# A change to a kernel

A Trainium2 kernel in raw Bass. Each change is traced through the code before it is run; then its result is given, and at the end why.

## The inputs

The reference program's inputs, by name, type and shape:

~~~text
x: float32 [625, 1024]
src: int32 [20000]
dst: int32 [20000]
edge_type_2: int32 [20000]
L0_gnn_ln_weight: float32 [1024]
L0_gnn_W_rel: float32 [2, 1024, 286]
L0_gnn_W_root: float32 [1024, 286]
L0_gnn_conv_bias: float32 [286]
L0_gnn_wo_weight: float32 [286, 1024]
L0_ffn_rW: float32 [1024, 8]
L0_ffn_rb: float32 [8]
L0_ffn_W1: float32 [8, 1024, 256]
L0_ffn_b1: float32 [8, 256]
L0_ffn_W2: float32 [8, 256, 1024]
L0_ffn_b2: float32 [8, 1024]
L0_ffn_sW1: float32 [2, 1024, 256]
L0_ffn_sb1: float32 [2, 256]
L0_ffn_sW2: float32 [2, 256, 1024]
L0_ffn_sb2: float32 [2, 1024]
~~~

## The kernel

This version passes the check below. Parts that the changes do not touch are left out, as marked.

~~~python
import concourse.bass as bass
from concourse import mybir
from contextlib import ExitStack
F32 = mybir.dt.float32
F32R = mybir.dt.float32r
F16 = mybir.dt.float16
I32 = mybir.dt.int32
U32 = mybir.dt.uint32
ALU = mybir.AluOpType
ACT = mybir.ActivationFunctionType
AX = mybir.AxisListType
class Tally:
    def __init__(self, sem):
        self.sem, self.n, self.off = sem, 0, 0
    def mark(self, ins):
        ins.then_inc(self.sem, 1)
        self.n += 1
        return self.n + self.off
    def now(self):
        return self.n + self.off
def window_regs(eng, win, NW, at, G):
    first = eng.value_load(win[0:1, bass.ds(at, 1)], min_val=0, max_val=G - 1)
    number = eng.value_load(win[0:1, bass.ds(NW + at, 1)], min_val=1, max_val=G)
    before = eng.value_load(win[0:1, bass.ds(2 * NW + at, 1)], min_val=0, max_val=NW * G)
    return first, number, before
def program(nc, x, src, dst, rel, ln_w, w_rel, w_root, conv_b, wo, rw, rb, w1, b1, w2, b2, sw1, sb1, sw2, sb2, out):
    N, D = x.shape
    E = src.shape[0]
    R, _, F = w_rel.shape
    NE, _, HID = w1.shape
    NS = sw1.shape[0]
    NX = NE + NS
    P = 128
    T = -(-N // P)
    rows = [min(P, N - t * P) for t in range(T)]
    KD = D // P
    KH = HID // P
    NP = 628
    NL = NP // 2
    CE = 125
    CG = 4
    EG = CG * CE
    G = E // EG
    assert G * EG == E
    KEYS = R * N
    WK = 126
    WD = WK // R
    NW = -(-KEYS // WK)
    ND = NW * WD
    NSRC = N + 1
    NSL = NSRC // 2
    FK = 96
    KF = -(-F // FK)
    frows = [min(FK, F - k * FK) for k in range(KF)]
    DH = D // 2
    ctx = ExitStack()
    with ctx:
        def sb(name, shape, dt=F32):
            return ctx.enter_context(nc.sbuf_tensor(name, shape, dt))
        def sem(name):
            return ctx.enter_context(nc.semaphore(name))
        xt = sb("xt", [P, 2, KD, NP], F32R)
        y_acc = sb("y_acc", [P, T, D])
        ident = sb("ident", [P, P])
        W_REL, W_ROOT, W_O = R * KD * F, KD * F, KF * D
        UNIT = KD * HID
        assert UNIT == KH * D
        arena_r = sb("arena_r", [P, 8 * UNIT + 4 * KH * NP], F32R)
        at = 0
        def cut(n):
            nonlocal at
            at += n
            return arena_r[:, at - n:at]
        rel_hl = [cut(W_REL).rearrange("p (r k f) -> p r k f", r=R, k=KD) for _ in range(2)]
# ... lines 75 to 78 left out
        at = 0
# ... lines 80 to 88 left out
        a_t = big[:, 0:T * R * ND].rearrange("p (s r d) -> p s r d", s=T, r=R)
        wb = big[:, 0:NX * NP].rearrange("p (e n) -> p e n", e=NX)
        SLOT = KD * F
        raw = sb("raw", [P, 2 * SLOT])
        slot = [raw[:, i * SLOT:(i + 1) * SLOT] for i in range(2)]
        h_rel = raw[:, 0:T * R * F].rearrange("p (t r f) -> p t r f", t=T, r=R)
        cnt_sb = [raw[0:WK, 2 * SLOT - (u + 1) * NSRC:2 * SLOT - u * NSRC] for u in range(2)]
        assert T * R * F + 2 * NSRC <= 2 * SLOT
        work = sb("work", [P, 2 * D])
        src_i = work[0:G, 0:EG].bitcast(I32)
        key_f = work[0:G, EG:2 * EG]
        src_f = work[0:G, 2 * EG:3 * EG]
        key_hot = [work[0:CE, c * (WK // 2):(c + 1) * (WK // 2)].bitcast(F16) for c in range(CG)]
        hot_at = CG * WK // 2
        src_hot = [work[0:CE, hot_at + c * NSL:hot_at + (c + 1) * NSL].bitcast(F16) for c in range(CG)]
# ... lines 104 to 107 left out
        iota = late[:, 0:NW * WK // 2].bitcast(F16)
        b2_sb = late[0:NX, :]
        mid = sb("mid", [P, 3 * F])
        z_sb, m_sb, e_sb = (mid[:, i * F:(i + 1) * F] for i in range(3))
        w_t = mid[0:NX, 0:NP]
        key_t = mid[0:CE, 0:CG * G].rearrange("p (j g) -> p j g", j=CG)
        src_t = mid[0:CE, CG * G:2 * CG * G].rearrange("p (j g) -> p j g", j=CG)
        diag = mid[0:WK, 2 * CG * G:2 * CG * G + WK]
# ... lines 116 to 123 left out
        b1_t = sb("b1_t", [P, NX * KH])
# ... lines 125 to 127 left out
        rstd = sb("rstd", [P, T])
        minus_half = sb("minus_half", [P, 1])
        rstd_1 = sb("rstd_1", [P, T])
        nmr = sb("nmr", [P, T])
# ... lines 132 to 140 left out
        win = sb("win", [1, 3 * NW], I32)
        cnt = sb("cnt", [WK, 2])
        inv = sb("inv", [WK, 2])
# ... lines 144 to 153 left out
        w_sb = sb("w_sb", [P, T, NX])
        ps = [ctx.enter_context(nc.psum_tensor(f"ps{i}", [P, 2, 512], F32)) for i in range(4)]
        def ps_rows(n):
            return ps[n % 2 if n < T else 1][:, :, :].rearrange("p a (b c) -> p (a b) c", c=P)
# ... lines 158 to 162 left out
        s_b2 = sem("s_b2")
        s_raw = [sem(f"s_raw{i}") for i in range(2)]
        s_const = sem("s_const")
        s_hi = sem("s_hi")
        s_lo = sem("s_lo")
        s_v = sem("s_v")
# ... lines 169 to 172 left out
        s_rt = sem("s_rt")
        s_win = sem("s_win")
# ... lines 175 to 179 left out
        s_xh = sem("s_xh")
# ... lines 181 to 183 left out
        s_xlo = sem("s_xlo")
        s_hot = [sem(f"s_hot{u}") for u in range(2)]
        s_used = [sem(f"s_used{u}") for u in range(2)]
        s_c = sem("s_c")
        s_cs = sem("s_cs")
        s_dgc = sem("s_dgc")
        s_dg = sem("s_dg")
        s_ct = sem("s_ct")
        s_at = sem("s_at")
        s_h = sem("s_h")
        s_hs = sem("s_hs")
        s_agg = sem("s_agg")
        s_m = sem("s_m")
# ... lines 197 to 200 left out
        s_ylo = sem("s_ylo")
# ... lines 202 to 205 left out
        s_b1t = sem("s_b1t")
        s_bt = sem("s_bt")
# ... lines 208 to 211 left out
        s_gd = sem("s_gd")
        s_ge = sem("s_ge")
        s_w = sem("s_w")
        s_wt = sem("s_wt")
        s_wts = sem("s_wts")
# ... lines 217 to 219 left out
        f_g = sem("f_g")
# ... lines 221 to 226 left out
        NG = 5
        NPAIR = NX // 2
        NRP = NE // 2
        def unit(pair, u):
            return NG + 4 * pair + u
        def w_slot(u):
            return (NG + u) % 2
# ... lines 234 to 236 left out
            def load_x(t):
                sp.dma_start(y_acc[0:rows[t], t, :], x[t * P:t * P + rows[t], :]).then_inc(s_x[t], 16)
            def raw_free(n):
                if not isinstance(n, int) or n >= 2:
                    sp.wait_ge(s_lo, n - 1)
# ... lines 242 to 264 left out
            def load_pair(w1s, w2s, pair):
                for u in range(4):
                    raw_free(unit(pair, u))
                    s = w_slot(u)
                    if u < 2:
                        sp.dma_start(slot[s][:, 0:UNIT].rearrange("p (k n) -> p k n", k=KD),
                                     w1s(u)).then_inc(s_raw[s], 16)
                    else:
                        sp.dma_start(slot[s][:, 0:UNIT].rearrange("p (k n) -> p k n", k=KH),
                                     w2s(u - 2)).then_inc(s_raw[s], 16)
# ... lines 275 to 285 left out
        N_CONST = 14
        def kf2(v, n):
            return v.rearrange("p (k n) -> p k n", k=n)
        gnn_units = [(kf2(slot[0], KD), rel_hl[0][:, 0], rel_hl[1][:, 0]),
                     (kf2(slot[1], KD), rel_hl[0][:, 1], rel_hl[1][:, 1]),
                     (kf2(slot[0], KD), root_hl[0], root_hl[1]),
                     (kf2(slot[1][0:FK, 0:2 * D], 2), wo_hl[0][0:FK, 0:2], wo_hl[1][0:FK, 0:2]),
                     (slot[0][0:frows[2], 0:D], wo_hl[0][0:frows[2], 2], wo_hl[1][0:frows[2], 2])]
        @block.gpsimd
        def _(pool):
# ... lines 296 to 320 left out
            own = Tally(s_p)
            pool.wait_ge(s_const, N_CONST)
            def row_scale(t, n):
                r = rows[t]
                pool.wait_ge(s_mv, n + 1)
                own.mark(pool.tensor_scalar(rstd[0:r, t:t + 1], mv[0:r, t, 1:2], 1.0, 1e-5, ALU.mult, ALU.add))
                pool.wait_ge(s_p, own.n)
                own.mark(pool.tensor_tensor(rstd[0:r, t:t + 1], rstd[0:r, t:t + 1], minus_half[0:r, :], ALU.pow))
                pool.wait_ge(s_p, own.n)
                own.mark(pool.tensor_scalar(rstd_1[0:r, t:t + 1], rstd[0:r, t:t + 1], 1.0, 1.0, ALU.mult, ALU.add))
                pool.tensor_scalar(nmr[0:r, t:t + 1], mv[0:r, t, 0:1], rstd[0:r, t:t + 1], -1.0,
                                   ALU.mult, ALU.mult).then_inc(s_ln, 1)
            row_scale(0, 0)
            for t in range(T):
                r = rows[t]
                if t + 1 < T:
                    row_scale(t + 1, t + 1)
                pool.wait_ge(s_h0, t + 1)
                own.mark(pool.tensor_scalar(rms[0:r, t:t + 1], sumsq[0:r, t:t + 1], 1.0 / D, 1e-6,
                                            ALU.mult, ALU.add))
                pool.wait_ge(s_p, own.n)
                pool.tensor_tensor(rms[0:r, t:t + 1], rms[0:r, t:t + 1], minus_half[0:r, :],
                                   ALU.pow).then_inc(s_rms, 1)
            for n, (raw_v, hi_v, lo_v) in enumerate(gnn_units):
                pool.wait_ge(s_hi, n + 1)
                pool.tensor_tensor(lo_v, raw_v, hi_v.bitcast(F32), ALU.subtract).then_inc(s_lo, 1)
            for t in range(T):
                row_scale(t, T + t)
        def unit_views(u):
            raw_v = slot[w_slot(u)][:, 0:UNIT]
            if u < 2:
                return [kf2(raw_v, KD)] + [w[:, u] for w in w1_hl]
            return [kf2(raw_v, KH)] + [w[:, u - 2] for w in w2_hl]
        def block_of(b):
            return b // 2, b % 2
        @block.scalar
        def _(act):
            v = Tally(s_a)
            for to, frm in ((dst_i, dst), (rel_i, rel), (src_i, src)):
                act.dma_start(to, frm.rearrange("(p e) -> p e", e=EG)).then_inc(s_edge, 16)
            act.dma_start(b1_rows[0:NE * KH, :], b1.rearrange("e (m p) -> (e m) p", p=P)).then_inc(s_b1, 16)
            act.dma_start(b1_rows[NE * KH:NX * KH, :], sb1.rearrange("e (m p) -> (e m) p", p=P)).then_inc(s_b1, 16)
            def split_rows(t, n):
                act.wait_ge(s_xr, n + 1)
                act.activation(xt[:, 0, :, t * P:t * P + rows[t]],
                               ps_rows(n)[:, :, 0:rows[t]], ACT.Copy).then_inc(s_xhi, 1)
            for s in range(T + 1):
                if s < T:
                    t, r = s, rows[s]
                    act.wait_ge(s_ln, t + 1)
# ... lines 371 to 375 left out
                    act.wait_ge(s_a, v.n)
                    act.activation(xn[t % 2][0:r, :], h0[t % 2][0:r, :], ACT.Square,
                                   accum_out=sumsq[0:r, t:t + 1]).then_inc(s_h0, 1)
                    act.activation(y_acc[0:r, t, :], y_acc[0:r, t, :], ACT.Identity,
                                   bias=nmr[0:r, t:t + 1], scale=rstd_1[0:r, t:t + 1]).then_inc(s_xh, 1)
                if s >= 1:
                    split_rows(s - 1, s - 1)
            for n, (raw_v, hi_v, lo_v) in enumerate(gnn_units):
                act.wait_ge(s_raw[n % 2], 16 * (n // 2 + 1))
                act.activation(hi_v, raw_v, ACT.Copy).then_inc(s_hi, 1)
            act.wait_ge(s_small, 32)
            act.activation(rw_hl[:, :, 0, :], rw_sb[:, :, :], ACT.Copy).then_inc(s_rw, 1)
            act.wait_ge(s_bt, 1)
            act.activation(b1_t[:, :], ps[2][:, 1, 0:NX * KH], ACT.Copy).then_inc(s_b1t, 1)
            act.activation(ident_r[:, :], ident[:, :], ACT.Copy).then_inc(s_b1t, 1)
            act.wait_ge(s_n, T)
            act.wait_ge(s_lo, NG)
            def window_out(w):
                act.wait_ge(s_ct, w + 2)
                act.activation(a_t[:, 0:T - 1, :, w * WD:(w + 1) * WD],
                               ps[2][:, 0, 0:(T - 1) * WK].rearrange("p (s d r) -> p s r d", s=T - 1, r=R),
                               ACT.Copy)
                act.activation(a_t[0:rows[-1], T - 1, :, w * WD:(w + 1) * WD],
                               ps[2][0:rows[-1], 1, 0:WK].rearrange("p (d r) -> p r d", r=R),
                               ACT.Copy).then_inc(s_at, 1)
            for i in range(NW // 2):
                for u in range(2):
                    w = 2 * i + u
                    act.wait_ge(s_c, w + 1)
                    act.wait_ge(s_ct, 2 * i + 1)
                    act.activation(cnt_sb[u].rearrange("p (a n) -> p a n", a=2), ps[u][0:WK, :, 0:NSL], ACT.Copy,
                                   accum_out=cnt[:, u:u + 1]).then_inc(s_cs, 1)
                window_out(2 * i)
                act.wait_ge(s_h, i + 1)
                act.activation(h_rel[0:rows[i], i], ps[3][0:rows[i], :, 0:F], ACT.Copy).then_inc(s_hs, 1)
                window_out(2 * i + 1)
            for s in range(T + 4):
                if s < T:
                    r = rows[s]
                    act.wait_ge(s_m, s + 1)
                    act.activation(e_sb[0:r, :], m_sb[0:r, :], ACT.Exp).then_inc(s_e, 1)
                t = s - 1
# ... lines 418 to 436 left out
            def split_hi(pair, u):
                n = unit(pair, u)
                raw_v, hi_v, _ = unit_views(u)
                act.wait_ge(s_raw[w_slot(u)], 16 * ((n - w_slot(u)) // 2 + 1) if isinstance(pair, int)
                            else 16 * ((NG + u - w_slot(u)) // 2 + 1) + 32 * pair)
                if u < 2:
                    act.wait_ge(f_h, 2 * KH * pair)
                else:
                    act.wait_ge(f_y, 2 * T * pair)
                act.activation(hi_v, raw_v, ACT.Copy).then_inc(s_hi, 1)
            def hidden(pair, q, first_expert):
                hq = 2 * KH * pair + q
                act.wait_ge(f_h, hq + 1)
                act.wait_ge(f_lo, hq - 1) if not isinstance(hq, int) or hq >= 1 else None
                e = first_expert + q // KH
                col = b1_t[:, bass.ds(e * KH + q % KH, 1)] if not isinstance(e, int) else \
                    b1_t[:, e * KH + q % KH:e * KH + q % KH + 1]
                act.activation(g_sb[q % 2].rearrange("p (a n) -> p a n", a=2), ps[q % 2][:, :, 0:NL],
                               ACT.Gelu, bias=col).then_inc(f_g, 1)
            def hidden_hi(pair, q):
                hq = 2 * KH * pair + q
                act.wait_ge(f_m, hq + 1)
                act.wait_ge(f_y, 2 * T * pair)
                act.activation(ht_hl[0][:, q, :], g_sb[q % 2], ACT.Copy).then_inc(f_hi, 1)
# ... lines 461 to 483 left out
            def wb_copy(e):
                act.wait_ge(s_wb, e + 1)
                act.activation(wb[:, e, 0:N + 1], ps[2 + e % 2][:, :, :].rearrange("p a n -> p (a n)")[:, 0:N + 1],
                               ACT.Copy).then_inc(s_wbs, 1)
# ... lines 488 to 494 left out
        def _(dve):
            v = Tally(s_v)
            def step(ins):
                v.mark(ins)
                dve.wait_ge(s_v, v.n)
# ... lines 500 to 507 left out
            def stats(t, n, ready, value):
                r = rows[t]
                dve.wait_ge(ready, value)
                for h in range(2):
                    v.mark(dve.bn_stats(st[0:r, h, :], y_acc[0:r, t, h * 512:(h + 1) * 512]))
                dve.wait_ge(s_v, v.n)
                dve.bn_aggr(mv[0:r, t, :], st[0:r, :, :]).then_inc(s_mv, 1)
                dve.wait_ge(s_mv, n + 1)
            def split_rows_lo(t, n):
                dve.wait_ge(s_xhi, n + 1)
                cols = slice(t * P, t * P + rows[t])
                dve.tensor_tensor(xt[:, 1, :, cols], ps_rows(n)[:, :, 0:rows[t]],
                                  xt[:, 0, :, cols].bitcast(F32), ALU.subtract).then_inc(s_xlo, 1)
            def ranges():
                dve.wait_ge(s_kt, 1)
                dve.tensor_copy(key_t, ps[2][0:CE, 0, 0:CG * G].rearrange("p (j g) -> p j g", j=CG))
                step(dve.tensor_copy(src_t, ps[2][0:CE, 0, CG * G:2 * CG * G].rearrange("p (j g) -> p j g", j=CG)))
                kmin, kmax = ps[3][0:NW, 0, 0:G], ps[3][0:NW, 0, G:2 * G]
                step(dve.tensor_scalar(act_a, kmax, first_key[:, :], None, ALU.is_ge))
                step(dve.scalar_tensor_tensor(act_a, kmin, last_key[:, :], act_a, ALU.is_le, ALU.mult))
                step(dve.tensor_tensor(act_b, act_a, down, ALU.mult))
                step(dve.tensor_tensor(act_a, act_a, up, ALU.mult))
                step(dve.tensor_reduce(rng[:, 0:1], act_b, AX.X, ALU.max))
                step(dve.tensor_reduce(rng[:, 1:2], act_a, AX.X, ALU.max))
                step(dve.tensor_scalar(rng[:, 2:3], rng[:, 0:1], -1.0, float(G), ALU.mult, ALU.add))
                step(dve.tensor_scalar(rng[:, 2:3], rng[:, 2:3], float(G - 1), None, ALU.min))
                step(dve.tensor_tensor(rng[:, 3:4], rng[:, 1:2], rng[:, 2:3], ALU.subtract))
                dve.tensor_scalar(rng[:, 3:4], rng[:, 3:4], 1.0, None, ALU.max).then_inc(s_rng, 1)
            for s in range(T + 2):
# ... lines 537 to 539 left out
                if 0 <= t < T:
# ... lines 541 to 544 left out
                    dve.scalar_tensor_tensor(xn[t % 2][0:r, :], h0[t % 2][0:r, :], rms[0:r, t:t + 1],
                                             lnw_row[0:r, :], ALU.mult, ALU.mult).then_inc(s_n, 1)
                t = s - 2
                if 0 <= t < T:
                    split_rows_lo(t, t)
                if s == 0:
                    ranges()
            dve.wait_ge(s_rt, 1)
            dve.tensor_copy(win[:, :], ps[3][0:1, 1, 0:3 * NW]).then_inc(s_win, 1)
            dve.wait_ge(s_win, 1)
            with dve.Fori(0, NW // 2) as i:
                for u in range(2):
                    first, number, before = window_regs(dve, win, NW, 2 * i + u, G)
                    with dve.Fori(0, number) as j:
                        group = nc.s_assert_within(
                            first + j, 0, G - 1, skip_runtime_bounds_check_because=
                            "first + number is the end of the window's range, at most G whatever the keys are")
                        for h in range(2):
                            dve.wait_ge(s_used[h], before + j + 1)
                            for c in (2 * h, 2 * h + 1):
                                dve.tensor_scalar(key_hot[c], iota[0:CE, bass.ds(2 * WK * i + WK * u, WK)],
                                                  key_t[:, c, bass.ds(group, 1)], None, ALU.is_equal)
                                ins = dve.tensor_scalar(src_hot[c], iota[0:CE, 0:NSRC],
                                                        src_t[:, c, bass.ds(group, 1)], None, ALU.is_equal)
                            ins.then_inc(s_hot[h], 1)
                for u in range(2):
                    dve.wait_ge(s_cs, 2 * i + u + 1)
                    dve.wait_ge(s_ct, 2 * i + u + 1)
                    base = 2 * (2 * i + u)
                    dve.tensor_scalar(cnt[:, u:u + 1], cnt[:, u:u + 1], 1.0, None, ALU.max).then_inc(s_dgc, 1)
                    dve.wait_ge(s_dgc, base + 1)
                    dve.reciprocal(inv[:, u:u + 1], cnt[:, u:u + 1]).then_inc(s_dgc, 1)
                    dve.wait_ge(s_dgc, base + 2)
                    dve.tensor_scalar(diag, ident[0:WK, 0:WK], inv[:, u:u + 1], None,
                                      ALU.mult).then_inc(s_dg, 1)
            dve.wait_ge(s_rw, 1)
            dve.tensor_tensor(rw_hl[:, :, 1, :], rw_sb[:, :, :], rw_hl[:, :, 0, :].bitcast(F32),
                              ALU.subtract).then_inc(s_rw, 1)
            for s in range(T + 5):
                if s < T:
# ... lines 585 to 588 left out
                    step(dve.tensor_tensor(z_sb[0:r, :], ps[2 + s % 2][0:r, 0, 0:F], bias_row[0:r, :], ALU.add))
                    dve.tensor_scalar(m_sb[0:r, :], z_sb[0:r, :], 0.0, None, ALU.min).then_inc(s_m, 1)
                    step(dve.tensor_scalar(z_sb[0:r, :], z_sb[0:r, :], 0.0, None, ALU.max))
                    dve.wait_ge(s_e, s + 1)
# ... lines 593 to 613 left out
            def split_lo(pair, u):
                raw_v, hi_v, lo_v = unit_views(u)
                dve.wait_ge(s_hi, unit(pair, u) + 1)
                dve.tensor_tensor(lo_v, raw_v, hi_v.bitcast(F32), ALU.subtract).then_inc(s_lo, 1)
# ... lines 618 to 648 left out
            def hidden_scale(pair, q, e):
                hq = 2 * KH * pair + q
                dve.wait_ge(f_g, hq + 1)
                if e is None:
                    dve.tensor_scalar(g_sb[q % 2], g_sb[q % 2], 1.0 / NS, None, ALU.mult).then_inc(f_m, 1)
                else:
                    row = wb[:, bass.ds(e + q // KH, 1), :].rearrange("p a n -> p (a n)") \
                        if not isinstance(e, int) else wb[:, e + q // KH, :]
                    dve.tensor_tensor(g_sb[q % 2], g_sb[q % 2], row, ALU.mult).then_inc(f_m, 1)
            def hidden_lo(pair, q):
                hq = 2 * KH * pair + q
                dve.wait_ge(f_hi, hq + 1)
                dve.tensor_tensor(ht_hl[1][:, q, :], g_sb[q % 2], ht_hl[0][:, q, :].bitcast(F32),
                                  ALU.subtract).then_inc(f_lo, 1)
            def add_block(pair, b):
                t, h = block_of(b)
                n = 2 * T * pair + b
                dve.wait_ge(f_y, n + 1)
                dve.wait_ge(f_acc, n - 2 * T + 1) if not isinstance(pair, int) or pair > 0 else None
                dve.tensor_tensor(y_acc[0:rows[t], t, h * DH:(h + 1) * DH], y_acc[0:rows[t], t, h * DH:(h + 1) * DH],
                                  ps[2 + b % 4 // 2][0:rows[t], b % 2, :], ALU.add).then_inc(f_acc, 1)
            def pair_dve(pair, e, last):
# ... lines 671 to 681 left out
                    hidden_lo(pair, q)
                if e is None:
                    dve.wait_ge(s_wt, 1)
                    dve.tensor_copy(w_t[:, 0:N], ps[2][0:NX, :, :].rearrange("p a n -> p (a n)")[:, 0:N]) \
                       .then_inc(s_wts, 1)
                for b in range(2 * T):
                    add_block(pair, b)
# ... lines 689 to 699 left out
        def _(pe):
            def hilo(out_ap, parts, start=True, stop=True):
                n = 3 * len(parts)
                k = 0
                for (lh, ll), (rh, rl) in parts:
                    for a, b in ((lh, rh), (lh, rl), (ll, rh)):
                        ins = pe.matmul(out_ap, a, b, start=start and k == 0, stop=stop and k == n - 1)
                        k += 1
                return ins
            for primed in (*s_used, s_ct):
                pe.sem_inc(primed, 1)
            pe.wait_ge(s_const, N_CONST)
            pe.wait_ge(s_kf, 1)
            for n, v in enumerate((key_f, src_f)):
# ... lines 714 to 720 left out
            pe.wait_ge(s_b1, 32)
            pe.transpose(ps[2][:, 1, 0:NX * KH], b1_rows[:, :], ident[0:NX * KH, 0:NX * KH]).then_inc(s_bt, 1)
            def rows_t(source, ready, t, n):
                pe.wait_ge(ready, t + 1)
                if n >= 2:
                    pe.wait_ge(s_xlo, n - 1 if n < T else n)
                for k in range(KD):
                    ins = pe.transpose(ps_rows(n)[:, k, 0:rows[t]], source[t % 2][0:rows[t], k * P:(k + 1) * P],
                                       ident[0:rows[t], 0:rows[t]])
                ins.then_inc(s_xr, 1)
# ... lines 731 to 733 left out
            pe.matmul(ps[3][0:1, 1, 0:NW], rng[:, 2:3], ident[0:NW, 0:NW], start=True, stop=True)
            pe.matmul(ps[3][0:1, 1, NW:2 * NW], rng[:, 3:4], ident[0:NW, 0:NW], start=True, stop=True)
            pe.matmul(ps[3][0:1, 1, 2 * NW:3 * NW], rng[:, 3:4], tri[:, :], start=True, stop=True).then_inc(s_rt, 1)
            for t in range(2, T):
                rows_t(xn, s_n, t, t)
            pe.wait_ge(s_b1t, 1)
            pe.wait_ge(s_win, 1)
            pe.wait_ge(s_xlo, T)
            def window_counts(w):
                first, number, before = window_regs(pe, win, NW, w, G)
                u = w % 2
                if w >= 2:
                    pe.wait_ge(s_cs, w - 1)
                for a in range(2):
                    pe.matmul(ps[u][0:WK, a, 0:NSL], zeros[:, 0:WK], zeros[:, 0:NSL],
                              start=True, stop=False)
                with pe.Fori(0, number) as j:
                    for h in range(2):
                        pe.wait_ge(s_hot[h], before + j + 1)
                        for c in (2 * h, 2 * h + 1):
                            for a in range(2):
                                ins = pe.matmul(ps[u][0:WK, a, 0:NSL], key_hot[c],
                                                src_hot[c][:, a * NSL:(a + 1) * NSL], start=False, stop=False)
                        ins.then_inc(s_used[h], 1)
                for a in range(2):
                    ins = pe.matmul(ps[u][0:WK, a, 0:NSL], zeros[:, 0:WK], zeros[:, 0:NSL],
                                    start=False, stop=True)
                ins.then_inc(s_c, 1)
            def window_transpose(w):
                pe.wait_ge(s_dg, w + 1)
                if w >= 1:
                    pe.wait_ge(s_at, w)
                for s in range(T):
                    ins = pe.matmul(ps[2][0:rows[s], s // 4, (s % 4) * WK:(s % 4 + 1) * WK],
                                    cnt_sb[w % 2][:, s * P:s * P + rows[s]], diag, start=True, stop=True)
                ins.then_inc(s_ct, 1)
            def project(t, r):
                cols = slice(t * P, t * P + rows[t])
                return hilo(ps[3][0:rows[t], r, 0:F],
                            [((xt[:, 0, k, cols], xt[:, 1, k, cols]), (rel_hl[0][:, r, k], rel_hl[1][:, r, k]))
                             for k in range(KD)])
            for i in range(NW // 2):
                window_counts(2 * i)
                if i == 0:
                    pe.wait_ge(s_lo, R)
                else:
                    pe.wait_ge(s_hs, i)
                project(i, 0)
                window_counts(2 * i + 1)
                window_transpose(2 * i)
                project(i, 1).then_inc(s_h, 1)
                window_transpose(2 * i + 1)
            def aggregate(t):
                pe.wait_ge(s_ylo, t - 1) if t >= 2 else None
                cols = slice(t * P, t * P + rows[t])
                o = ps[2 + t % 2][0:rows[t], 0, 0:F]
                hilo(o, [((xt[:, 0, k, cols], xt[:, 1, k, cols]), (root_hl[0][:, k], root_hl[1][:, k]))
                         for k in range(KD)], stop=False)
                for r in range(R):
                    for s in range(T):
                        ins = pe.matmul(o, a_t[0:rows[s], s, r, cols], h_rel[0:rows[s], s, r, :],
                                        start=False, stop=(r == R - 1 and s == T - 1))
                ins.then_inc(s_agg, 1)
            pe.wait_ge(s_lo, NG)
            pe.wait_ge(s_at, NW)
            pe.wait_ge(s_hs, T)
            for s in range(T + 4):
                if s < T:
                    aggregate(s)
                t = s - 1
                if 0 <= t < T:
                    pe.wait_ge(s_y, t + 1)
                    for k in range(KF):
                        ins = pe.transpose(ps[2 + t % 2][0:frows[k], 1, k * P:k * P + rows[t]],
                                           z_sb[0:rows[t], k * FK:k * FK + frows[k]], ident[0:rows[t], 0:rows[t]])
                    ins.then_inc(s_yt, 1)
                t = s - 2
                if 0 <= t < T:
                    pe.wait_ge(s_ylo, t + 1)
                    if t >= 1:
                        pe.wait_ge(s_x2, t)
# ... lines 815 to 832 left out
            def up_expert(pair, e):
                pe.wait_ge(s_lo, unit(pair, e) + 1)
                for m in range(KH):
                    q = KH * e + m
                    hq = 2 * KH * pair + q
                    if not isinstance(pair, int) or hq >= 2:
                        pe.wait_ge(f_g, hq - 1)
                    for a in range(2):
                        ins = hilo(ps[q % 2][:, a, 0:NL],
                                   [((w1_hl[0][:, e, k, m * P:(m + 1) * P], w1_hl[1][:, e, k, m * P:(m + 1) * P]),
                                     (xt[:, 0, k, a * NL:(a + 1) * NL], xt[:, 1, k, a * NL:(a + 1) * NL]))
                                    for k in range(KD)])
                    ins.then_inc(f_h, 1)
            def down_pair(pair, bias):
                def part(b, experts, start, stop):
                    t, h = block_of(b)
                    cols = slice(t * P, t * P + rows[t])
                    return hilo(ps[2 + b % 4 // 2][0:rows[t], b % 2, :],
                                [((ht_hl[0][:, KH * e + m, cols], ht_hl[1][:, KH * e + m, cols]),
                                  (w2_hl[0][:, e, m, h * DH:(h + 1) * DH], w2_hl[1][:, e, m, h * DH:(h + 1) * DH]))
                                 for e in experts for m in range(KH)], start=start, stop=stop)
                def opened(b):
                    n = 2 * T * pair + b
                    if not isinstance(n, int) or n >= 4:
                        pe.wait_ge(f_acc, n - 1 if b < 2 else n - 3)
                    if bias:
                        t, h = block_of(b)
                        pe.matmul(ps[2 + b % 4 // 2][0:rows[t], b % 2, :], w_t[:, t * P:t * P + rows[t]],
                                  b2_sb[:, h * DH:(h + 1) * DH], start=True, stop=False)
                    return not bias
                pe.wait_ge(s_lo, unit(pair, 2) + 1)
                pe.wait_ge(f_lo, 2 * KH * pair + KH)
                for b in range(4):
                    part(b, (0,), opened(b), False)
                pe.wait_ge(s_lo, unit(pair, 3) + 1)
                pe.wait_ge(f_lo, 2 * KH * pair + 2 * KH)
                for b in range(2 * T):
                    if b < 4:
                        ins = part(b, (1,), False, True)
                    else:
                        ins = part(b, (0, 1), opened(b), True)
                    ins.then_inc(f_y, 1)
            def pair_pe(pair):
                up_expert(pair, 0)
                up_expert(pair, 1)
                down_pair(pair, False)
# ... lines 879 to 882 left out
                                   g_t[:, t * P:t * P + rows[t]], ident[0:2 * NE, 0:2 * NE])
            ins.then_inc(s_g, 1)
            up_expert(0, 1)
            pe.wait_ge(s_w, 1)
            for t in range(T):
                ins = pe.transpose(ps[2][:, :, :].rearrange("p a n -> p (a n)")[0:NX, t * P:t * P + rows[t]],
                                   w_sb[0:rows[t], t, :], ident[0:rows[t], 0:rows[t]])
            ins.then_inc(s_wt, 1)
            pe.wait_ge(s_wts, 1)
            pe.wait_ge(s_b2, 32)
            down_pair(0, True)
            pe.wait_ge(s_wr, 1)
            pe.wait_ge(s_b1t, 2)
            for e in range(NE):
                if e < 2:
# ... lines 898 to 911 left out
INS = ["x", "src", "dst", "edge_type_2", "L0_gnn_ln_weight", "L0_gnn_W_rel", "L0_gnn_W_root", "L0_gnn_conv_bias",
       "L0_gnn_wo_weight", "L0_ffn_rW", "L0_ffn_rb", "L0_ffn_W1", "L0_ffn_b1", "L0_ffn_W2", "L0_ffn_b2",
       "L0_ffn_sW1", "L0_ffn_sb1", "L0_ffn_sW2", "L0_ffn_sb2"]
def kernel(**inputs):
# ... lines 916 to 920 left out
    for name in INS:
        a = np.ascontiguousarray(inputs[name])
        arrays[f"in_{name}"] = a
        args.append(nc.dram_tensor(f"in_{name}", a.shape, mybir.dt.from_np(a.dtype), kind="ExternalInput").ap())
    out = nc.dram_tensor("out", inputs["x"].shape, F32, kind="ExternalOutput").ap()
# ... lines 926 to 928 left out
~~~

## The check

Each version is built for the chip and then run in the instruction-level simulator with its race detector on. The run must end, and the outputs must be finite and agree with the reference within bounds. A version can fail by a data race, a semaphore race, a deadlock, NaN or inf, wrong values, a read of memory that it has not written, or a refusal by the build. The simulator fills memory that was never written with NaN and refuses most reads of bytes that still belong to an earlier tile.

## Change 1, to the kernel above

~~~diff
--- before.py
+++ after.py
@@ -91,9 +91,11 @@
         SLOT = KD * F
         raw = sb("raw", [P, 2 * SLOT])
         slot = [raw[:, i * SLOT:(i + 1) * SLOT] for i in range(2)]
-        h_rel = raw[:, 0:T * R * F].rearrange("p (t r f) -> p t r f", t=T, r=R)
+        h_at = {0: SLOT - 2 * R * F, 1: SLOT - R * F, 2: 0, 3: SLOT, 4: R * F}
+        assert T == len(h_at) and 4 * R * F <= SLOT and SLOT - 2 * R * F >= D
+        h_rel = [raw[:, h_at[t]:h_at[t] + R * F].rearrange("p (r f) -> p r f", r=R) for t in range(T)]
         cnt_sb = [raw[0:WK, 2 * SLOT - (u + 1) * NSRC:2 * SLOT - u * NSRC] for u in range(2)]
-        assert T * R * F + 2 * NSRC <= 2 * SLOT
+        assert R * F + 2 * NSRC <= SLOT
         work = sb("work", [P, 2 * D])
         src_i = work[0:G, 0:EG].bitcast(I32)
         key_f = work[0:G, EG:2 * EG]
@@ -186,7 +188,6 @@
         s_used = [sem(f"s_used{u}") for u in range(2)]
         s_c = sem("s_c")
         s_cs = sem("s_cs")
-        s_dgc = sem("s_dgc")
         s_dg = sem("s_dg")
         s_ct = sem("s_ct")
         s_at = sem("s_at")
@@ -327,9 +328,15 @@
                 pool.wait_ge(s_p, own.n)
                 own.mark(pool.tensor_tensor(rstd[0:r, t:t + 1], rstd[0:r, t:t + 1], minus_half[0:r, :], ALU.pow))
                 pool.wait_ge(s_p, own.n)
-                own.mark(pool.tensor_scalar(rstd_1[0:r, t:t + 1], rstd[0:r, t:t + 1], 1.0, 1.0, ALU.mult, ALU.add))
+                if n < T:
+                    own.mark(pool.tensor_scalar(rstd_1[0:r, t:t + 1], rstd[0:r, t:t + 1], 1.0, 1.0,
+                                                ALU.mult, ALU.add))
                 pool.tensor_scalar(nmr[0:r, t:t + 1], mv[0:r, t, 0:1], rstd[0:r, t:t + 1], -1.0,
                                    ALU.mult, ALU.mult).then_inc(s_ln, 1)
+            def unit_lo(n):
+                raw_v, hi_v, lo_v = gnn_units[n]
+                pool.wait_ge(s_hi, n + 1)
+                pool.tensor_tensor(lo_v, raw_v, hi_v.bitcast(F32), ALU.subtract).then_inc(s_lo, 1)
             row_scale(0, 0)
             for t in range(T):
                 r = rows[t]
@@ -341,9 +348,14 @@
                 pool.wait_ge(s_p, own.n)
                 pool.tensor_tensor(rms[0:r, t:t + 1], rms[0:r, t:t + 1], minus_half[0:r, :],
                                    ALU.pow).then_inc(s_rms, 1)
-            for n, (raw_v, hi_v, lo_v) in enumerate(gnn_units):
-                pool.wait_ge(s_hi, n + 1)
-                pool.tensor_tensor(lo_v, raw_v, hi_v.bitcast(F32), ALU.subtract).then_inc(s_lo, 1)
+                if t in (1, 2):
+                    unit_lo(t - 1)
+            for n in range(2, NG):
+                unit_lo(n)
+            for t in range(T):
+                r = rows[t]
+                pool.tensor_scalar(y_acc[0:r, t, :], y_acc[0:r, t, :], rstd_1[0:r, t:t + 1], nmr[0:r, t:t + 1],
+                                   ALU.mult, ALU.add).then_inc(s_xh, 1)
             for t in range(T):
                 row_scale(t, T + t)
         def unit_views(u):
@@ -351,6 +363,10 @@
             if u < 2:
                 return [kf2(raw_v, KD)] + [w[:, u] for w in w1_hl]
             return [kf2(raw_v, KH)] + [w[:, u - 2] for w in w2_hl]
+        def h_bank(t):
+            return 2 if t == 1 else 3
+        def projected(w):
+            return (2 + w // R, w % R) if w < R * (T - 2) else (None, None)
         def block_of(b):
             return b // 2, b % 2
         @block.scalar
@@ -364,6 +380,14 @@
                 act.wait_ge(s_xr, n + 1)
                 act.activation(xt[:, 0, :, t * P:t * P + rows[t]],
                                ps_rows(n)[:, :, 0:rows[t]], ACT.Copy).then_inc(s_xhi, 1)
+            def unit_hi(n):
+                raw_v, hi_v, _ = gnn_units[n]
+                act.wait_ge(s_raw[n % 2], 16 * (n // 2 + 1))
+                act.activation(hi_v, raw_v, ACT.Copy).then_inc(s_hi, 1)
+            def h_out(t):
+                act.wait_ge(s_h, t + 1)
+                act.wait_ge(s_lo, 3 if t < 2 else NG)
+                act.activation(h_rel[t][0:rows[t]], ps[h_bank(t)][0:rows[t], :, 0:F], ACT.Copy).then_inc(s_hs, 1)
             for s in range(T + 1):
                 if s < T:
                     t, r = s, rows[s]
@@ -376,39 +400,43 @@
                     act.wait_ge(s_a, v.n)
                     act.activation(xn[t % 2][0:r, :], h0[t % 2][0:r, :], ACT.Square,
                                    accum_out=sumsq[0:r, t:t + 1]).then_inc(s_h0, 1)
-                    act.activation(y_acc[0:r, t, :], y_acc[0:r, t, :], ACT.Identity,
-                                   bias=nmr[0:r, t:t + 1], scale=rstd_1[0:r, t:t + 1]).then_inc(s_xh, 1)
                 if s >= 1:
                     split_rows(s - 1, s - 1)
-            for n, (raw_v, hi_v, lo_v) in enumerate(gnn_units):
-                act.wait_ge(s_raw[n % 2], 16 * (n // 2 + 1))
-                act.activation(hi_v, raw_v, ACT.Copy).then_inc(s_hi, 1)
+                if s in (1, 2, 4):
+                    unit_hi(min(s - 1, 2))
+                if s == 2:
+                    act.wait_ge(s_bt, 1)
+                    act.activation(b1_t[:, :], ps[2][:, 1, 0:NX * KH], ACT.Copy).then_inc(s_b1t, 1)
+            h_out(0)
+            unit_hi(3)
+            h_out(1)
+            unit_hi(4)
             act.wait_ge(s_small, 32)
             act.activation(rw_hl[:, :, 0, :], rw_sb[:, :, :], ACT.Copy).then_inc(s_rw, 1)
-            act.wait_ge(s_bt, 1)
-            act.activation(b1_t[:, :], ps[2][:, 1, 0:NX * KH], ACT.Copy).then_inc(s_b1t, 1)
             act.activation(ident_r[:, :], ident[:, :], ACT.Copy).then_inc(s_b1t, 1)
             act.wait_ge(s_n, T)
-            act.wait_ge(s_lo, NG)
+            act.wait_ge(s_lo, 4)
             def window_out(w):
-                act.wait_ge(s_ct, w + 2)
+                act.wait_ge(s_ct, w + 1)
                 act.activation(a_t[:, 0:T - 1, :, w * WD:(w + 1) * WD],
                                ps[2][:, 0, 0:(T - 1) * WK].rearrange("p (s d r) -> p s r d", s=T - 1, r=R),
                                ACT.Copy)
                 act.activation(a_t[0:rows[-1], T - 1, :, w * WD:(w + 1) * WD],
                                ps[2][0:rows[-1], 1, 0:WK].rearrange("p (d r) -> p r d", r=R),
                                ACT.Copy).then_inc(s_at, 1)
-            for i in range(NW // 2):
-                for u in range(2):
-                    w = 2 * i + u
-                    act.wait_ge(s_c, w + 1)
-                    act.wait_ge(s_ct, 2 * i + 1)
-                    act.activation(cnt_sb[u].rearrange("p (a n) -> p a n", a=2), ps[u][0:WK, :, 0:NSL], ACT.Copy,
-                                   accum_out=cnt[:, u:u + 1]).then_inc(s_cs, 1)
-                window_out(2 * i)
-                act.wait_ge(s_h, i + 1)
-                act.activation(h_rel[0:rows[i], i], ps[3][0:rows[i], :, 0:F], ACT.Copy).then_inc(s_hs, 1)
-                window_out(2 * i + 1)
+            for w in range(NW):
+                u = w % 2
+                act.wait_ge(s_c, w + 1)
+                if w >= 2:
+                    act.wait_ge(s_ct, w - 1)
+                act.activation(cnt_sb[u].rearrange("p (a n) -> p a n", a=2), ps[u][0:WK, :, 0:NSL], ACT.Copy,
+                               accum_out=cnt[:, u:u + 1]).then_inc(s_cs, 1)
+                if w >= 1:
+                    window_out(w - 1)
+                t, r = projected(w)
+                if t is not None and r == R - 1:
+                    h_out(t)
+            window_out(NW - 1)
             for s in range(T + 4):
                 if s < T:
                     r = rows[s]
@@ -549,34 +577,37 @@
                     split_rows_lo(t, t)
                 if s == 0:
                     ranges()
-            dve.wait_ge(s_rt, 1)
-            dve.tensor_copy(win[:, :], ps[3][0:1, 1, 0:3 * NW]).then_inc(s_win, 1)
+                if s == 2:
+                    dve.wait_ge(s_rt, 1)
+                    dve.tensor_copy(win[:, :], ps[3][0:1, 1, 0:3 * NW]).then_inc(s_win, 1)
             dve.wait_ge(s_win, 1)
-            with dve.Fori(0, NW // 2) as i:
-                for u in range(2):
-                    first, number, before = window_regs(dve, win, NW, 2 * i + u, G)
-                    with dve.Fori(0, number) as j:
-                        group = nc.s_assert_within(
-                            first + j, 0, G - 1, skip_runtime_bounds_check_because=
-                            "first + number is the end of the window's range, at most G whatever the keys are")
-                        for h in range(2):
-                            dve.wait_ge(s_used[h], before + j + 1)
-                            for c in (2 * h, 2 * h + 1):
-                                dve.tensor_scalar(key_hot[c], iota[0:CE, bass.ds(2 * WK * i + WK * u, WK)],
-                                                  key_t[:, c, bass.ds(group, 1)], None, ALU.is_equal)
-                                ins = dve.tensor_scalar(src_hot[c], iota[0:CE, 0:NSRC],
-                                                        src_t[:, c, bass.ds(group, 1)], None, ALU.is_equal)
-                            ins.then_inc(s_hot[h], 1)
-                for u in range(2):
-                    dve.wait_ge(s_cs, 2 * i + u + 1)
-                    dve.wait_ge(s_ct, 2 * i + u + 1)
-                    base = 2 * (2 * i + u)
-                    dve.tensor_scalar(cnt[:, u:u + 1], cnt[:, u:u + 1], 1.0, None, ALU.max).then_inc(s_dgc, 1)
-                    dve.wait_ge(s_dgc, base + 1)
-                    dve.reciprocal(inv[:, u:u + 1], cnt[:, u:u + 1]).then_inc(s_dgc, 1)
-                    dve.wait_ge(s_dgc, base + 2)
-                    dve.tensor_scalar(diag, ident[0:WK, 0:WK], inv[:, u:u + 1], None,
-                                      ALU.mult).then_inc(s_dg, 1)
+            def window_hots(w):
+                first, number, before = window_regs(dve, win, NW, w, G)
+                with dve.Fori(0, number) as j:
+                    group = nc.s_assert_within(
+                        first + j, 0, G - 1, skip_runtime_bounds_check_because=
+                        "first + number is the end of the window's range, at most G whatever the keys are")
+                    for h in range(2):
+                        dve.wait_ge(s_used[h], before + j + 1)
+                        for c in (2 * h, 2 * h + 1):
+                            dve.tensor_scalar(key_hot[c], iota[0:CE, w * WK:(w + 1) * WK],
+                                              key_t[:, c, bass.ds(group, 1)], None, ALU.is_equal)
+                            ins = dve.tensor_scalar(src_hot[c], iota[0:CE, 0:NSRC],
+                                                    src_t[:, c, bass.ds(group, 1)], None, ALU.is_equal)
+                        ins.then_inc(s_hot[h], 1)
+            def window_diag(w):
+                u = w % 2
+                dve.wait_ge(s_cs, w + 1)
+                step(dve.tensor_scalar(cnt[:, u:u + 1], cnt[:, u:u + 1], 1.0, None, ALU.max))
+                step(dve.reciprocal(inv[:, u:u + 1], cnt[:, u:u + 1]))
+                if w >= 1:
+                    dve.wait_ge(s_ct, w)
+                dve.tensor_scalar(diag, ident[0:WK, 0:WK], inv[:, u:u + 1], None, ALU.mult).then_inc(s_dg, 1)
+            for w in range(NW):
+                window_hots(w)
+                if w >= 1:
+                    window_diag(w - 1)
+            window_diag(NW - 1)
             dve.wait_ge(s_rw, 1)
             dve.tensor_tensor(rw_hl[:, :, 1, :], rw_sb[:, :, :], rw_hl[:, :, 0, :].bitcast(F32),
                               ALU.subtract).then_inc(s_rw, 1)
@@ -682,7 +713,7 @@
                     hidden_lo(pair, q)
                 if e is None:
                     dve.wait_ge(s_wt, 1)
-                    dve.tensor_copy(w_t[:, 0:N], ps[2][0:NX, :, :].rearrange("p a n -> p (a n)")[:, 0:N]) \
+                    dve.tensor_copy(w_t[:, 0:N], ps[0][0:NX, :, :].rearrange("p a n -> p (a n)")[:, 0:N]) \
                        .then_inc(s_wts, 1)
                 for b in range(2 * T):
                     add_block(pair, b)
@@ -706,8 +737,8 @@
                         ins = pe.matmul(out_ap, a, b, start=start and k == 0, stop=stop and k == n - 1)
                         k += 1
                 return ins
-            for primed in (*s_used, s_ct):
-                pe.sem_inc(primed, 1)
+            for used in s_used:
+                pe.sem_inc(used, 1)
             pe.wait_ge(s_const, N_CONST)
             pe.wait_ge(s_kf, 1)
             for n, v in enumerate((key_f, src_f)):
@@ -734,10 +765,23 @@
             pe.matmul(ps[3][0:1, 1, 0:NW], rng[:, 2:3], ident[0:NW, 0:NW], start=True, stop=True)
             pe.matmul(ps[3][0:1, 1, NW:2 * NW], rng[:, 3:4], ident[0:NW, 0:NW], start=True, stop=True)
             pe.matmul(ps[3][0:1, 1, 2 * NW:3 * NW], rng[:, 3:4], tri[:, :], start=True, stop=True).then_inc(s_rt, 1)
+            def project(t, r):
+                cols = slice(t * P, t * P + rows[t])
+                return hilo(ps[h_bank(t)][0:rows[t], r, 0:F],
+                            [((xt[:, 0, k, cols], xt[:, 1, k, cols]), (rel_hl[0][:, r, k], rel_hl[1][:, r, k]))
+                             for k in range(KD)])
             for t in range(2, T):
                 rows_t(xn, s_n, t, t)
-            pe.wait_ge(s_b1t, 1)
-            pe.wait_ge(s_win, 1)
+                if t < 4:
+                    pe.wait_ge(s_xlo, t - 1)
+                    if t == 2:
+                        pe.wait_ge(s_win, 1)
+                        pe.wait_ge(s_lo, R)
+                    else:
+                        pe.wait_ge(s_b1t, 1)
+                    for r in range(R):
+                        ins = project(t - 2, r)
+                    ins.then_inc(s_h, 1)
             pe.wait_ge(s_xlo, T)
             def window_counts(w):
                 first, number, before = window_regs(pe, win, NW, w, G)
@@ -767,31 +811,29 @@
                     ins = pe.matmul(ps[2][0:rows[s], s // 4, (s % 4) * WK:(s % 4 + 1) * WK],
                                     cnt_sb[w % 2][:, s * P:s * P + rows[s]], diag, start=True, stop=True)
                 ins.then_inc(s_ct, 1)
-            def project(t, r):
-                cols = slice(t * P, t * P + rows[t])
-                return hilo(ps[3][0:rows[t], r, 0:F],
-                            [((xt[:, 0, k, cols], xt[:, 1, k, cols]), (rel_hl[0][:, r, k], rel_hl[1][:, r, k]))
-                             for k in range(KD)])
-            for i in range(NW // 2):
-                window_counts(2 * i)
-                if i == 0:
-                    pe.wait_ge(s_lo, R)
+            for w in range(NW):
+                window_counts(w)
+                if w == 0:
+                    pe.wait_ge(s_hs, 2)
                 else:
-                    pe.wait_ge(s_hs, i)
-                project(i, 0)
-                window_counts(2 * i + 1)
-                window_transpose(2 * i)
-                project(i, 1).then_inc(s_h, 1)
-                window_transpose(2 * i + 1)
+                    window_transpose(w - 1)
+                t, r = projected(w)
+                if t is not None:
+                    pe.wait_ge(s_hs, t)
+                    ins = project(t, r)
+                    if r == R - 1:
+                        ins.then_inc(s_h, 1)
+            window_transpose(NW - 1)
             def aggregate(t):
-                pe.wait_ge(s_ylo, t - 1) if t >= 2 else None
+                if t >= 2:
+                    pe.wait_ge(s_m, t - 1)
                 cols = slice(t * P, t * P + rows[t])
                 o = ps[2 + t % 2][0:rows[t], 0, 0:F]
                 hilo(o, [((xt[:, 0, k, cols], xt[:, 1, k, cols]), (root_hl[0][:, k], root_hl[1][:, k]))
                          for k in range(KD)], stop=False)
                 for r in range(R):
                     for s in range(T):
-                        ins = pe.matmul(o, a_t[0:rows[s], s, r, cols], h_rel[0:rows[s], s, r, :],
+                        ins = pe.matmul(o, a_t[0:rows[s], s, r, cols], h_rel[s][0:rows[s], r, :],
                                         start=False, stop=(r == R - 1 and s == T - 1))
                 ins.then_inc(s_agg, 1)
             pe.wait_ge(s_lo, NG)
@@ -803,6 +845,8 @@
                 t = s - 1
                 if 0 <= t < T:
                     pe.wait_ge(s_y, t + 1)
+                    if t >= 2:
+                        pe.wait_ge(s_ylo, t - 1)
                     for k in range(KF):
                         ins = pe.transpose(ps[2 + t % 2][0:frows[k], 1, k * P:k * P + rows[t]],
                                            z_sb[0:rows[t], k * FK:k * FK + frows[k]], ident[0:rows[t], 0:rows[t]])
@@ -855,22 +899,32 @@
                     n = 2 * T * pair + b
                     if not isinstance(n, int) or n >= 4:
                         pe.wait_ge(f_acc, n - 1 if b < 2 else n - 3)
-                    if bias:
-                        t, h = block_of(b)
-                        pe.matmul(ps[2 + b % 4 // 2][0:rows[t], b % 2, :], w_t[:, t * P:t * P + rows[t]],
-                                  b2_sb[:, h * DH:(h + 1) * DH], start=True, stop=False)
-                    return not bias
+                    return True
                 pe.wait_ge(s_lo, unit(pair, 2) + 1)
                 pe.wait_ge(f_lo, 2 * KH * pair + KH)
+                if bias:
+                    pe.wait_ge(s_gd, 1)
                 for b in range(4):
                     part(b, (0,), opened(b), False)
+                if bias:
+                    pe.wait_ge(s_w, 1)
+                    pe.wait_ge(f_g, 2 * KH)
+                    for t in range(T):
+                        ins = pe.transpose(ps[0][:, :, :].rearrange("p a n -> p (a n)")
+                                           [0:NX, t * P:t * P + rows[t]],
+                                           w_sb[0:rows[t], t, :], ident[0:rows[t], 0:rows[t]])
+                    ins.then_inc(s_wt, 1)
                 pe.wait_ge(s_lo, unit(pair, 3) + 1)
                 pe.wait_ge(f_lo, 2 * KH * pair + 2 * KH)
                 for b in range(2 * T):
-                    if b < 4:
-                        ins = part(b, (1,), False, True)
-                    else:
-                        ins = part(b, (0, 1), opened(b), True)
+                    ins = part(b, (1,) if b < 4 else (0, 1), b >= 4 and opened(b), not bias)
+                    if bias:
+                        t, h = block_of(b)
+                        if b == 0:
+                            pe.wait_ge(s_wts, 1)
+                            pe.wait_ge(s_b2, 32)
+                        ins = pe.matmul(ps[2 + b % 4 // 2][0:rows[t], b % 2, :], w_t[:, t * P:t * P + rows[t]],
+                                        b2_sb[:, h * DH:(h + 1) * DH], start=False, stop=True)
                     ins.then_inc(f_y, 1)
             def pair_pe(pair):
                 up_expert(pair, 0)
@@ -883,13 +937,6 @@
                                    g_t[:, t * P:t * P + rows[t]], ident[0:2 * NE, 0:2 * NE])
             ins.then_inc(s_g, 1)
             up_expert(0, 1)
-            pe.wait_ge(s_w, 1)
-            for t in range(T):
-                ins = pe.transpose(ps[2][:, :, :].rearrange("p a n -> p (a n)")[0:NX, t * P:t * P + rows[t]],
-                                   w_sb[0:rows[t], t, :], ident[0:rows[t], 0:rows[t]])
-            ins.then_inc(s_wt, 1)
-            pe.wait_ge(s_wts, 1)
-            pe.wait_ge(s_b2, 32)
             down_pair(0, True)
             pe.wait_ge(s_wr, 1)
             pe.wait_ge(s_b1t, 2)
~~~

### Trace

**Step 1. The diff in order.**
- Views: `h_rel` becomes five separate pieces of `raw`; two asserts change. `s_dgc` is dropped.
- Pool: `rstd_1` is computed only for n < T. `unit_lo` moves into the tile loop. `y_acc` is rewritten by Pool and increments `s_xh`.
- ACT: `unit_hi` and the `b1_t` copy are interleaved; `h_out`, `h_bank` and `projected` are new; the window loop is skewed by one.
- DVE: `win` is copied at s == 2. `window_hots` and `window_diag` are unrolled and skewed. `w_t` is read from ps[0].
- PE: `s_ct` is no longer primed. Tiles 0 and 1 are projected early into ps[3] and ps[2]. The window loop is skewed. `aggregate` waits on `s_m`, and the z transposes on `s_ylo`. The gate transposes go to ps[0], and the bias matmul comes last in its group.

**Step 2. Sizes.** The 512-wide `bn_stats` halves and DH give D = 1024, KD = 8. R = 2, WD = 63. Three chunks of 96 give F in 193..288. The arena must hold at least 48F + 6144 columns, so HID = 128 (10704) is too small and HID is at least 256; `slot[s][:, 0:UNIT]` then needs F ≥ 256. So `SLOT - 2 * R * F` = 4F ≥ 1024 holds. N = 625 gives T = 5, NW = 10. The asserts pass.

**Step 3. Does any `h_rel` piece overlap live bytes?** With F = 256: h0 at 1024:1536, h1 at 1536:2048, h2 at 0:512, h4 at 512:1024, h3 at 2048:2560. `cnt_sb` starts at 4096 - 1256 = 2840 or later. Unit 4 is loaded into `slot[0][0:frows[2], 0:D]`, columns 0:1024, while h0 and h1 are live from 1024 on. They are written after `s_lo` 3, when unit 2's last reader of slot 0 is done. h2 to h4 wait for `s_lo` NG. `cnt_sb` in slot 1 waits for `s_lo` 4, unit 3's last read. The SP wait before unit 5 is left out; the old layout needed it too.

**Step 4. Early units: can the engines wait in a circle?** Pool t=1 issues `rms`(1), then waits `s_hi` 1. ACT s=1 reaches `unit_hi(0)` after `split_rows(0)`, which needs `s_xr` 1, hence `s_n` 1 and `rms`(0): already issued. Pool t=2 waits `s_hi` 2, given at ACT s=2 after `s_xr` 2, which needs `rms`(1). ACT s=4 runs `unit_hi(2)`; its load needs `s_lo` 1. Pool reaches `unit_lo(2)` after `s_h0` 5, which ACT gives before `split_rows(3)`. ACT then takes `h_out(0)`, needing `s_lo` 3: no circle. Then `unit_hi(3)` needs only `s_lo` 2 for its load, and `unit_hi(4)` needs `s_lo` 3.

**Step 5. `win` at s == 2.** DVE waits `s_rt` after issuing xn 1 and `split_rows_lo(0)`. The PE lines before the range matmuls are partly left out; tiles 0 and 1 need `s_n` 1 and 2, both available. `ranges()` ran at s=0. `s_rt` can arrive.

**Step 6. Early projections.** Tile 0 writes both banks of ps[3]: `pe.wait_ge(s_win, 1)` puts this after DVE's copy, and after its earlier kmin/kmax reads. `xt` tile 0 is ready at `s_xlo` 1, the weights at `s_lo` 2. Tile 1 writes ps[2]: bank 0 was read by `ranges`, bank 1 by the `b1_t` copy, closed by `s_b1t` 1. Its `xt` needs `s_xlo` 2, which comes from DVE s=3 after ACT s=2. None of those waits needs PE to advance further.

**Step 7. Does Pool rewrite `y_acc` too early?** Its readers are bn_stats (`s_mv` 5 was waited) and ACT's first `h0` pass, partly left out; `s_h0` 5 follows it. Pool has no direct wait on its own `nmr` writes, and the Trainium skill says consecutive Pool instructions are no barrier between cores. ACT waited `s_ln` 5 before giving `s_h0` 5, and Pool waited that, so `nmr` is complete. `rstd_1` is covered by `pool.wait_ge(s_p, own.n)` at t=4. The operands are fp32 [P,1] pointers and SBUF tensors, legal on Pool. The formula is the same, x·(1+rstd)+nmr. `s_xh` is incremented before the second `row_scale` round waits for `s_mv` T+1. Readers of `s_xh`, and any of second-round `rstd_1`, are left out.

**Step 8. Window loop, w = 0, 1, 2.** PE counts(0) fills ps[0], waits `s_hs` 2, projects (2,0) into ps[3]. ACT w=0 copies `cnt_sb[0]`, `s_cs` 1. DVE runs hots(1), then diag(0). PE counts(1) runs on ps[1], then transpose(0) waits `s_dg` 1; ps[2] is free since `s_hs` 2. `s_ct` becomes 1; ACT window_out(0) waits for exactly 1, matching the unprimed count. project(2,1) gives `s_h` 3, and `h_out(2)` gives `s_hs` 3. At w=2, PE waits `s_cs` 1 for ps[0]; ACT waits `s_ct` 1 before reusing `cnt_sb[0]` and `cnt[:,0]`; DVE waits `s_ct` 1 before rewriting `diag`.

**Step 9. Middle and end.** At w=5, projected gives (4,1), `s_h` 5; PE had waited `s_hs` 4. hots(5) needs counts(5), which PE reaches after transpose(3), needing `s_dg` 4; diag(3) was issued in DVE's w=4 trip, before hots(5). transpose(4) needs `s_dg` 5, after hots(5), and PE finishes counts(5) first. At the end transpose(9) needs `s_dg` 10 and `s_at` 9; window_out(9) waits `s_ct` 10, and there are ten increments. Is `inv[:,u]` overwritten while diag(w-2) reads it? `s_cs` w+1 follows ACT's `s_ct` w-1, hence `s_dg` w-1. The `step` calls replace both `s_dgc` waits and lie outside any Fori. The iota slice reaches NW*WK = 1260, its full width.

**Step 10. `aggregate`.** For t=2, `s_m` 1 follows the `step` that read ps[2] bank 0. Bank 1 holds the transposes, now guarded by `s_ylo` t-1 before t's transposes. t=4 repeats it with `s_m` 3, `s_ylo` 3. aggregate(0) and (1) follow `s_at` 10 and `s_hs` 5. The wo product's bank is left out.

**Step 11. First pair.** Groups b=0..3 open in ps[2], ps[3] after `s_gd`; its increment is left out. The gate transposes enter ps[0] after `f_g` 4, so the gelu reads of hq 0..3 are done. DVE copies `w_t` after its hidden_lo calls, and PE waits `s_wts` before b=0's bias. Does that hold a circle? `f_g` 4 needs `f_lo` 2 and `f_h` 4, both earlier than the transposes. The open groups sit in other banks, so ps[0] starts clear no bits of theirs. Each group starts once and closes with the bias matmul; for b=4, `f_acc` 1 is met after `f_y` 1. The next write of ps[0] follows `s_wts` in PE order.

**Step 12. Forecast.** No printed line yields a fault. The riskiest new access is project(1) into ps[2], closed by `s_win`, `s_b1t` 1 and, for the later transposes, `s_hs` 2. What remains is in unprinted lines: `s_gd`, and whether any of them waits on the formerly primed `s_ct` or reads `rstd_1`. A pass is forecast.

Verdict before the run: it passes the check (chance of passing: 81 in 100).

### Result

The version passed the check.

## Why change 1 passed

A near version failed with a data race:

~~~text
PsumBankConflict: PSUM bank conflict (core 0): PE WRITE(ps3) and the earlier DVE READ(ps3) both use PSUM bank 6, partitions 0-31, and nothing orders them: the earlier instruction is DVE instruction #545 and engine PE is only synchronized with DVE instructions through #534.
Prior Instruction I-1906 : DVE TensorTensor out=[dt.float32@gate_set+32:[[40, 113], [1, 8]]] in=[dt.float32@ps3_set+72:[[1024, 113], [1, 8]], dt.float32@gate_set+32:[[40, 113], [1, 8]]] op=AluOpType.add  update:S[s_v]++1
[cut]
~~~

From that version to this one:

~~~diff
--- before.py
+++ after.py
@@ -903,4 +903,6 @@
                 pe.wait_ge(s_lo, unit(pair, 2) + 1)
                 pe.wait_ge(f_lo, 2 * KH * pair + KH)
+                if bias:
+                    pe.wait_ge(s_gd, 1)
                 for b in range(4):
                     part(b, (0,), opened(b), False)
~~~

The weakest place is the first pair's opening groups in `down_pair(0, True)`. The old PE stream ran `pe.wait_ge(s_w, 1)`, the gate transposes and `pe.wait_ge(s_wts, 1)` before `down_pair`. DVE's `w_t` copy, whose increment releases that last wait, likely came after its gate reads. Change 1 puts both waits behind the `part(b, (0,), opened(b), False)` loop for b = 0..3. Blocks b = 2 and 3 write `ps[3]`. What remains ahead of them, `s_lo` and `pe.wait_ge(f_lo, 2 * KH * pair + KH)`, covers only the weights and the first expert's hidden rows.

The added `pe.wait_ge(s_gd, 1)` fills the gap. Without it, the near version had PE writing ps3 while DVE #545, the `TensorTensor` reading `ps3_set` into `gate_set`, was unordered; PE was synchronized only through #534. Bank 6 is the first bank of `ps[3]`, so the PE write is likely block b = 2. The increment of `s_gd` is left out; that it follows #545 is inferred from the pass.

The deciding rule comes from the message and the Trainium skill's PSUM page: two engines on one bank and quadrant need an ordering, whatever the columns. The skill says the chip raises a collision error and does not stall.

The trace in hindsight. The forecast was right. Step 11 reached the deciding place, "Groups b=0..3 open in ps[2], ps[3] after `s_gd`", but never said which reads that wait holds back, nor that the moved `s_w` and `s_wts` waits had done so. Step 12 ranked "project(1) into ps[2]" as riskiest; the near run points to the opening groups in `ps[3]` instead. Step 11's `f_g` 4 holds: 8·HID ≤ 8F with F ≤ 288 leaves HID = 256, so KH = 2.

Steps 3, 5, 7, 10 and 11 rest partly on left-out lines. For the simulator, the pass settles the doubts about `s_gd`, a formerly primed `s_ct` and any `rstd_1` readers; the chip was not run.

To carry over. When a change moves a wait later in the PE stream, list every PSUM bank that the instructions now ahead of it write, and find for each the wait that still covers the other engine's last read there.
